# A change to a kernel

A Trainium2 kernel in Tile. Each change is traced through the code before it is run; then its result is given, and at the end why.

## The inputs

From the reference program:

~~~python
kernel_name = 'mk_adaln_d2_jaxref_r8_c41b63'
~~~

The reference program's inputs, by name, type and shape:

~~~text
L0_attn_x: float32 [8, 512, 128]
L0_attn_Wq: float32 [128, 128]
L0_attn_bq: float32 [128]
L0_attn_Aq: float32 [8, 128]
L0_attn_Bq: float32 [128, 8]
L0_attn_Wk: float32 [128, 128]
L0_attn_bk: float32 [128]
L0_attn_Ak: float32 [8, 128]
L0_attn_Bk: float32 [128, 8]
L0_attn_Wv: float32 [128, 128]
L0_attn_bv: float32 [128]
L0_attn_Av: float32 [8, 128]
L0_attn_Bv: float32 [128, 8]
L0_attn_Wo: float32 [128, 128]
L0_attn_bo: float32 [128]
L0_attn_Ao: float32 [8, 128]
L0_attn_Bo: float32 [128, 8]
L0_ffn_w_router: float32 [8, 128]
L0_ffn_W1: float32 [8, 512, 128]
L0_ffn_b1: float32 [8, 512]
L0_ffn_W2: float32 [8, 128, 512]
L0_ffn_b2: float32 [8, 128]
L0_ffn_Ws1: float32 [512, 128]
L0_ffn_bs1: float32 [512]
L0_ffn_Ws2: float32 [128, 512]
L0_ffn_bs2: float32 [128]
L0_c: float32 [8, 128]
L0_wmod: float32 [128, 768]
L1_attn_conv_w: float32 [128, 1, 4]
L1_attn_conv_b: float32 [128]
L1_attn_Win: float32 [128, 80]
L1_attn_b_in: float32 [80]
L1_attn_Wout: float32 [16, 128]
L1_attn_b_out: float32 [128]
L1_attn_A_log: float32 [16]
L1_ffn_dw_kernel: float32 [128, 1, 3]
L1_ffn_dw_bias: float32 [128]
L1_ffn_pw_w: float32 [128, 128]
L1_ffn_pw_b: float32 [128]
L1_ffn_router_w: float32 [8, 128]
L1_ffn_router_b: float32 [8]
L1_ffn_expert_w: float32 [8, 128, 128]
L1_ffn_expert_b: float32 [8, 128]
L1_ffn_out_w: float32 [128, 128]
L1_ffn_out_b: float32 [128]
L1_ffn_norm_w: float32 [128]
L1_ffn_ff_down_w: float32 [32, 128]
L1_ffn_ff_down_b: float32 [32]
L1_ffn_ff_up_w: float32 [128, 32]
L1_ffn_ff_up_b: float32 [128]
L1_c: float32 [8, 128]
L1_wmod: float32 [128, 768]
~~~

## The kernel

This version passes the check below. Parts that the changes do not touch are left out, as marked.

~~~python
import math
from contextlib import ExitStack
import concourse.bass as bass
import concourse.tile as tile
from concourse import mybir
from concourse.masks import make_identity
from concourse._compat import with_exitstack
from concourse.bass import IndirectOffsetOnAxis
FP = mybir.dt.float32
I32 = mybir.dt.int32
U32 = mybir.dt.uint32
AF = mybir.ActivationFunctionType
ALU = mybir.AluOpType
AX = mybir.AxisListType
PSUM = bass.MemoryType.PSUM
B, S, D = 8, 512, 128
P = 128
NC4 = S // P
NT = B * NC4
NE, NF = 8, 4
# ... lines 21 to 28 left out
CAP = tuple(n * S for n in PB)
NBLK = tuple(2 * n * S // BLK + NE - 1 for n in PB)
# ... lines 31 to 34 left out
for _name, _w in (
    ("bq", 1), ("bk", 1), ("bv", 1), ("bo", 1), ("bs2", 1), ("conv_b", 1), ("b_out", 1), ("dw_bias", 1),
    ("pw_b", 1), ("out_b", 1), ("norm_w", 1), ("ff_up_b", 1),
# ... lines 38 to 41 left out
NCOLS = _n
class InOrder:
    def __init__(self, engine, pin):
        self.engine, self.pin = engine, pin
    def __getattr__(self, name):
        call = getattr(self.engine, name)
        return lambda *args, **kwargs: self.pin(call(*args, **kwargs))
@with_exitstack
def tile_adaln_two_blocks(
    ctx: ExitStack,
    tc: tile.TileContext,
    x_in: bass.AP,
    pcols: bass.AP,
    wqkvo: bass.AP,
    lora: bass.AP,
    wmod: bass.AP,
    wrout: bass.AP,
    w1t: bass.AP,
    w2t: bass.AP,
    b2: bass.AP,
    win: bass.AP,
    ssm: bass.AP,
    l1w: bass.AP,
    rb: bass.AP,
    fdt: bass.AP,
    fut: bass.AP,
    fdb: bass.AP,
    out: bass.AP,
):
    nc = tc.nc
    pin = tc.keep_in_program_order
    V, A, G, Q = (InOrder(e, pin) for e in (nc.vector, nc.scalar, nc.gpsimd, nc.sync))
    T = nc.tensor
    const = ctx.enter_context(tc.tile_pool(name="const", bufs=1))
    stat = ctx.enter_context(tc.tile_pool(name="stat", bufs=4))
    def ct(shape, name):
        return const.tile(shape, FP, tag=name, name=name)
    pc = ct([P, NCOLS], "pc")
    Q.dma_start(out=pc, in_=pcols)
    xs = [ct([P, NC4, D], f"x{b}") for b in range(B)]
    def load_x(b):
        Q.dma_start(out=xs[b], in_=x_in[b].rearrange("(c p) d -> p c d", p=P))
    load_x(0)
    ident = ct([P, P], "ident")
    make_identity(nc, ident)
    wrout_sb = ct([P, 2, NE], "wrout_sb")
    b2_sb = ct([NE + 1, D], "b2_sb")
    ws1 = ct([P, NF * P], "ws1")
    ws2 = ct([P, NF, D], "ws2")
    win_sb = ct([P, 80], "win_sb")
    ssm_sb = ct([16, 6 + D], "ssm_sb")
# ... lines 93 to 100 stand in the diff
        c_bs2 = COLS["bs2"][0]
        Q.dma_start(out=b2_sb[NE : NE + 1, :], in_=pcols[:, c_bs2 : c_bs2 + 1].rearrange("p o -> o p"))
        Q.dma_start(out=ws1, in_=w1t[:, NE, :])
        Q.dma_start(out=ws2, in_=w2t[:, NE, :, :])
        Q.dma_start(out=win_sb, in_=win)
        Q.dma_start(out=ssm_sb, in_=ssm)
# ... lines 107 to 114 stand in the diff
    tri = ct([P, NE, NE], "tri")
    V.memset(tri, 0.0)
    for e in range(1, NE):
        V.memset(tri[:, e, 0:e], 1.0)
    ones = ct([P, P], "ones")
    V.memset(ones, 1.0)
    before = ct([P, P], "before")
    V.tensor_tensor_scan(before, ones, ident, 0.0, ALU.mult, ALU.add)
    V.tensor_sub(before, before, ident)
    count = ct([P, NBLK[0]], "count")
    V.tensor_tensor_scan(count, ones[:, 0 : NBLK[0]], ones[:, 0 : NBLK[0]], 0.0, ALU.mult, ALU.add)
    V.tensor_scalar(count, count, -1.0, None, ALU.add)
    mhalf = ct([P, NC4], "mhalf")
    V.memset(mhalf, -0.5)
    heads = ident.rearrange("p (j m d) -> p m j d", j=4, m=4, d=HD)
    mask = ct([P, 4], "mask")
    V.tensor_reduce(mask, heads, AX.XY, ALU.add)
    spare = ct([P, 4], "spare")
    V.tensor_reduce(spare, heads[:, :, :, 0], AX.X, ALU.add)
    zero = ct([P, 1], "zero")
    V.memset(zero, 0.0)
    zeros = ct([P, P], "zeros")
    V.memset(zeros, 0.0)
    mpads = []
    for m in range(4):
        mp = ct([P, NC4, P], f"mpad{m}")
        G.memset(mp, 0.0)
        mpads.append(mp)
    wqk = ct([P, 4, D], "wqk")
    bqs = ct([P, 1], "bqs")
    boe = ct([P, 1], "boe")
    sc_t = ct([P, 16], "silu_c")
    mod0 = ct([P, 6, B], "mod0")
    mod1 = ct([P, 6, B], "mod1")
    ga_rows = ct([P, B, D], "ga_rows")
    gab_rows = ct([P, B, D], "gab_rows")
    sb_rows = ct([P, B, D], "sb_rows")
    cb_rows = ct([P, B, D], "cb_rows")
    def new_stats(name):
        return ct([P, NT, 2], f"mv_{name}"), ct([P, NT], f"rstd_{name}")
    def stats(xap, mv, b):
        for c in range(NC4):
            st = stat.tile([P, 6], FP, tag="bnst", name="bnst")
            V.bn_stats(st, xap[:, c, :])
            V.bn_aggr(mv[:, b * NC4 + c, :], st)
    def modulate(dst, pt, mod, ks, kc, b):
        A.activation(
            dst,
            pt.rearrange("p c t -> p (c t)"),
            AF.Identity,
            bias=mod[:, ks, b : b + 1],
            scale=mod[:, kc, b : b + 1],
        )
    def folded(out, src):
        lead, n = list(src.shape[1:-1]), src.shape[-1]
        flat_n = math.prod(lead)
        names = "abc"[: len(lead)]
        sizes = dict(zip(names, lead))
        while n > 1:
            n //= 2
            if n > 1:
                dst = stat.tile([P, NC4 * NE * n], FP, tag=f"fold{n}", name=f"fold{n}", bufs=1)[:, 0 : flat_n * n]
                dst = dst.rearrange(f"p ({' '.join(names)} n) -> p {' '.join(names)} n", n=n, **sizes)
            else:
                dst = out.unsqueeze(len(lead) + 1)
            cut = (slice(None),) * (1 + len(lead))
            G.tensor_tensor(dst, src[cut + (slice(0, n),)], src[cut + (slice(n, 2 * n),)], ALU.add)
            src = dst
    def ranks(p, pool, on):
        shape = [P, NC4, NE, NE]
        pj = p.unsqueeze(2).to_broadcast(shape)
        pe = p.unsqueeze(3).to_broadcast(shape)
        gt = pool.tile(shape, FP, tag="rk_gt", name="rk_gt", bufs=1)
        eq = pool.tile(shape, FP, tag="rk_eq", name="rk_eq", bufs=1)
        V.tensor_tensor(gt, pj, pe, ALU.is_gt)
        V.tensor_tensor(eq, pj, pe, ALU.is_equal)
        G.tensor_tensor(eq, eq, tri.unsqueeze(1).to_broadcast(shape), ALU.mult)
# ... lines 192 to 198 left out
    def bc8(t):
        return t.unsqueeze(2).to_broadcast([P, NC4, NE])
    def root_begin(r, var, eps, scale=None, on=None):
        on = on or V
        v = stat.tile([P, NC4], FP, tag="var4", name="var4", bufs=8)
# ... lines 204 to 209 left out
    def root_end(r, v, on=None):
        on = on or V
        if on is V:
            q = stat.tile([P, NC4], FP, tag="var4", name="q4", bufs=8)
# ... lines 214 to 224 left out
    g_rows = [dram.tile([NE, S], FP, tag=f"g_rows{b}", name=f"g_rows{b}") for b in range(B)]
    m_rows = [dram.tile([B, D], FP, tag=f"m_rows{k}", name=f"m_rows{k}") for k in range(9)]
    h_chan = [dram.tile([P, S], FP, tag=f"h_chan{b}", name=f"h_chan{b}") for b in range(B)]
# ... lines 228 to 235 left out
    with tc.tile_pool(name="at", bufs=2) as at, tc.tile_pool(name="sc", bufs=4, space=PSUM) as psc, tc.tile_pool(
        name="mx", bufs=2, space=PSUM
    ) as pmx:
# ... lines 239 to 246 left out
        def pair(name):
            return pmx.tile([P, 2, S], FP, tag="mx", name=name)
        def bank(name):
            return psc.tile([P, NC4, P], FP, tag="sc", name=name)
        def flat(ps):
            return ps.rearrange("p c t -> p (c t)")
        def early(shape, name):
            return ate.tile([shape[0], S], FP, tag="es", name=name, bufs=ES)[:, 0 : shape[1]]
        wq_sb = early([P, S], "wq_sb")
        A.dma_start(out=wq_sb, in_=wqkvo.rearrange("p n d -> p (n d)"))
        lora_sb = [early([8, S], f"lora{i}") for i in range(2)]
# ... lines 258 to 260 left out
        for layer in range(2):
            parts = []
            for c0 in range(0, 6 * D, S):
                w = min(S, 6 * D - c0)
                t = early([P, w], f"wmod{layer}")
                Q.dma_start(out=t, in_=wmod[:, layer, c0 : c0 + w])
# ... lines 267 to 272 left out
        def silu_c():
            A.activation(sc_t, col("c0", 0, 16), AF.Silu)
        def modulation(layer, mod):
            pmv = flat(bank("pm0"))
# ... lines 277 to 289 left out
        def clamp(mod, scale):
            for k in (2, 5):
                g = mod[:, k, :]
                mag = stat.tile([P, B], FP, tag="mag", name="mag")
# ... lines 294 to 299 left out
        def low_rank():
            pl = bank("plr")
            for n in range(4):
                q = slice(n * D, (n + 1) * D)
                pin(T.matmul(pl[:, n, :], lhsT=lora_sb[0][:, q], rhs=lora_sb[1][:, q], start=True, stop=True))
            V.scalar_tensor_tensor(
                wqk.rearrange("p n d -> p (n d)"), flat(pl), LORA_SCALE, wq_sb, ALU.mult, ALU.add
            )
            V.tensor_scalar(bqs, col("bq"), QSCALE, None, ALU.mult)
        gab = ct([P, B], "gab")
        def out_bias():
            pe = bank("pe0")
            pin(T.matmul(pe[:, 0, 0:1], lhsT=wqk[:, 3, :], rhs=col("bv"), start=True, stop=True))
            V.tensor_add(boe, pe[:, 0, 0:1], col("bo"))
            V.tensor_scalar(gab, mod0[:, 2, :], boe, None, ALU.mult)
        def mod_rows(src, n):
            pg = bank("prow")
# ... lines 317 to 319 left out
            Q.dma_start(out=m_rows[n], in_=row)
        def mod_rows_in(dst, n):
            Q.dma_start(out=dst, in_=m_rows[n].partition_broadcast(P))
        batch, group, es_of, part_of = {}, {}, {}, {}
        def load_stats(b, c):
            st = stat.tile([P, 6], FP, tag="bnst", name="bnst")
# ... lines 326 to 333 left out
        def keep_busy(n):
            ps = bank("idle")
            for _ in range(n):
                pin(T.matmul(ps[:, 0, :], lhsT=ident, rhs=ident, start=True, stop=True))
        def load_batch(b, step):
            if step == 0:
                xh = ate.tile([P, NC4, D], FP, tag="xh", name="xh")
                for c in range(NC4):
                    i = b * NC4 + c
                    (V if b == 0 else G).tensor_scalar(
                        xh[:, c, :], xs[b][:, c, :], mv1[:, i, 0:1], rs1[:, i : i + 1], ALU.subtract, ALU.mult
                    )
                batch[b] = {"xh": xh}
            elif step == 1:
                G.tensor_tensor(xs[b], xs[b], gab_rows[:, b : b + 1, :].to_broadcast([P, NC4, D]), ALU.add)
            else:
                xh = batch[b].pop("xh")
                pt = bank("ptn")
                for c in range(NC4):
                    pin(T.transpose(pt[:, c, :], xh[:, c, :], ident))
                ht = ate.tile([P, S], FP, tag="ht", name="ht")
                modulate(ht, pt, mod0, 0, 1, b)
                batch[b]["ht"] = ht
        def project_batch(b, step):
            d = batch[b]
            if step == 0:
# ... lines 360 to 362 left out
                d["q"] = ate.tile([P, S], FP, tag="qf", name="qf", bufs=2)
                A.activation(d["q"], ps[:, 0, :], AF.Identity, bias=bqs, scale=QSCALE)
            else:
                d["k"] = ate.tile([P, S], FP, tag="kf", name="kf", bufs=2)
                A.activation(d["k"], d.pop("ps")[:, 1, :], AF.Identity, bias=col("bk"))
        def values(b):
            ht = batch[b]["ht"]
            ps = bank("pv")
# ... lines 371 to 376 left out
            A.copy(
                vaugs[b % 2].rearrange("p c h r -> p (c h) r")[:, :, 0:HD],
                flat(ps).rearrange("p (c d) -> p c d", d=HD),
            )
        def split(g):
            b, m = g // 4, g % 4
            sp = (m + 1) % 4
            qt = ate.tile([P, S], FP, tag="qt", name="qt", bufs=3)
            kt = ate.tile([P, S], FP, tag="kt", name="kt", bufs=3)
            (V if g == 0 else G).tensor_scalar(qt, batch[b]["q"], mask[:, m : m + 1], zero, ALU.mult, ALU.add)
            G.tensor_scalar(kt, batch[b]["k"], mask[:, m : m + 1], spare[:, sp : sp + 1], ALU.mult, ALU.add)
            group[g] = (qt, kt)
        def maxima(u, half):
# ... lines 390 to 404 left out
            mp = mpads[g % 4][:, qc, :].rearrange("p (j r) -> p j r", r=32)
            return lambda: V.tensor_reduce(mp[:, 2 * half : 2 * half + 2, r0], pm, AX.X, ALU.max)
        def maxima_first(u):
# ... lines 408 to 411 left out
            banks = [pm[:, 0, :], pm[:, 1, :], flat(bank("pm")), flat(bank("pm"))]
# ... lines 413 to 419 left out
            mp = mpads[g % 4][:, qc, :].rearrange("p (j r) -> p j r", r=32)
# ... lines 421 to 423 left out
        def max_done(g):
            qt, _ = group[g]
            pt = bank("pmt")
            for c in range(NC4):
                pin(T.transpose(pt[:, c, :], mpads[g % 4][:, c, :], ident))
            V.scalar_tensor_tensor(qt, flat(pt), -1.0, qt, ALU.mult, ALU.add)
        def scores(t, half):
# ... lines 431 to 433 left out
            for i in range(2):
                j = 2 * half + i
                r = 32 * j
                ps = flat(bank("ps"))
# ... lines 438 to 444 left out
        def exps(t, found):
            for j, ps in found:
                es = ate.tile([P, S], FP, tag="es", name="es", bufs=ES)
                A.activation(es, ps, AF.Exp)
                es_of[t, j] = es
        def weigh(g, qc):
            b, m = g // 4, g % 4
            q = slice(P * qc, P * qc + P)
            ps = bank("av")
# ... lines 454 to 467 left out
        def normalise(g):
            b, m = g // 4, g % 4
            part = part_of.pop(g)
            pt = bank("ppt")
# ... lines 472 to 476 left out
            rd = stat.tile([P, NC4, 4], FP, tag="rd", name="rd")
            V.reciprocal(rd, p4[:, :, :, HD])
            o4 = batch[b]["o"].rearrange("p c (j m d) -> p c j m d", j=4, m=4)[:, :, :, m, :]
            V.tensor_tensor(o4, p4[:, :, :, 0:HD], rd.unsqueeze(3).to_broadcast([P, NC4, 4, HD]), ALU.mult)
        def channels_back(b):
            o = batch[b]["o"]
            pt = bank("pot")
            for c in range(NC4):
                pin(T.transpose(pt[:, c, :], o[:, c, :], ident))
            ot = at.tile([P, S], FP, tag="ot", name="ot", bufs=1)
            A.copy(ot, flat(pt))
# ... lines 488 to 490 left out
        def out_proj(b):
            d = batch.pop(b)
            py = bank("py")
# ... lines 494 to 496 left out
        def out_stats(b, c):
            st = stat.tile([P, 6], FP, tag="bnst", name="bnst")
            V.bn_stats(st, xs[b][:, c, :])
            V.bn_aggr(mv2[:, b * NC4 + c, :], st)
        after = {}
# ... lines 502 to 540 left out
        for h in range(2):
            def kept(shape, name, kind=FP):
                return kp.tile(shape, kind, tag=f"{name}{h}", name=f"{name}{h}")
            half[h] = {
                "probs": kept([P, PC[h], NE], "probs"),
                "gate": kept([P, PC[h], NE + 1], "gate"),
# ... lines 547 to 554 left out
                "bias": kept([P, NBLK[h], NF], "bias"),
# ... lines 556 to 558 left out
            G.memset(half[h]["gate"][:, :, NE : NE + 1], 1.0)
        chosen = {}
        def tokens(b, step):
            toks = half[home(b)[0]]["tok"]
            if step == 0:
                r4, m4 = rs2[:, b * NC4 : (b + 1) * NC4], mv2[:, b * NC4 : (b + 1) * NC4, :]
                root_end(r4, root_begin(r4, m4[:, :, 1], 1e-5, on=G), on=G)
                nm = chosen["nm"] = stat.tile([P, NC4], FP, tag="nm", name="nm")
                G.tensor_tensor(nm, m4[:, :, 0], r4, ALU.mult)
                G.tensor_scalar(nm, nm, -1.0, None, ALU.mult)
            elif step <= NC4:
# ... lines 570 to 572 left out
                A.activation(
# ... lines 574 to 576 left out
                    bias=chosen["nm"][:, c : c + 1],
                    scale=rs2[:, b * NC4 + c : b * NC4 + c + 1],
                )
            else:
                tok = toks[b]
                G.tensor_tensor(tok, tok, cb_rows[:, b : b + 1, :].to_broadcast([P, NC4, D]), ALU.mult)
                G.tensor_tensor(tok, tok, sb_rows[:, b : b + 1, :].to_broadcast([P, NC4, D]), ALU.add)
        def turn(b):
            tok = half[home(b)[0]]["tok"][b]
            pt = bank("ptf")
            for c in range(NC4):
                pin(T.transpose(pt[:, c, :], tok[:, c, :], ident))
            hf = fr.tile([P, S], FP, tag="hf", name="hf", bufs=1)
            A.copy(hf, flat(pt))
            Q.dma_start(out=h_chan[b], in_=hf)
            half[home(b)[0]]["hf"] = hf
        def route(b):
            h, j = home(b)
            hh, i4 = half[h], slice(NC4 * j, NC4 * j + NC4)
            pl = bank("pl")
# ... lines 597 to 603 left out
        def choose(b, step):
            h, j = home(b)
            hh, i4 = half[h], slice(NC4 * j, NC4 * j + NC4)
            pr = hh["probs"][:, i4, :]
            if step == 0:
                mx = stat.tile([P, NC4], FP, tag="mx4", name="mx4")
                V.tensor_reduce(mx, pr, AX.X, ALU.max)
                G.tensor_tensor(pr, pr, bc8(mx), ALU.subtract)
            elif step == 1:
                A.activation(pr, pr, AF.Exp)
            elif step == 2:
                sm = stat.tile([P, NC4], FP, tag="sm4", name="sm4")
# ... lines 616 to 620 left out
            else:
# ... lines 622 to 627 left out
                G.tensor_tensor(hh["gate"][:, i4, 0:NE], sel, pr, ALU.mult)
                tmp = fr.tile([P, 2, NC4, NE], FP, tag="tmp", name="tmp")
                G.tensor_tensor(tmp, which, pr.unsqueeze(1).to_broadcast([P, 2, NC4, NE]), ALU.mult)
                folded(hh["gates"][:, :, i4], tmp)
        def place(b, step):
            h, j = home(b)
            hh, i4 = half[h], slice(NC4 * j, NC4 * j + NC4)
            if step == 0:
                sel = chosen[b]
                ps = bank("pcount")
# ... lines 638 to 651 left out
            else:
                inc = chosen.pop("inc")
                tmp = fr.tile([P, 2, NC4, NE], FP, tag="tmp", name="tmp")
                at_e = inc.rearrange("p e c -> p c e").unsqueeze(1).to_broadcast([P, 2, NC4, NE])
# ... lines 656 to 672 left out
        def table(h, step):
# ... lines 674 to 677 left out
            if step == 0:
                own = stat.tile([P, NE], FP, tag="own", name="own")
                V.scalar_tensor_tensor(own, count[:, 0:NE], -float(CAP[h]), hh["next"], ALU.mult, ALU.add)
                cmp = tt(NE * j, "cmp").rearrange("p (e j) -> p e j", j=j)
                steps = stat.tile([P, CAP[0] // BLK], FP, tag="steps", name="steps")[:, 0:j]
                V.tensor_scalar(steps, count[:, 0:j], float(BLK), None, ALU.mult)
                V.tensor_tensor(
                    cmp,
                    own.unsqueeze(2).to_broadcast([P, NE, j]),
                    steps.unsqueeze(1).to_broadcast([P, NE, j]),
                    ALU.is_gt,
                )
                ends = stat.tile([P, NE], FP, tag="ends", name="ends")
                V.tensor_reduce(ends, cmp, AX.X, ALU.add)
                cmp = tt(NE * NE, "cmp").rearrange("p (e j) -> p e j", j=NE)
                V.tensor_tensor(cmp, ends.unsqueeze(1).to_broadcast([P, NE, NE]), tri, ALU.mult)
                ahead = stat.tile([P, NE], FP, tag="ahead", name="ahead")
# ... lines 695 to 699 left out
            elif step == 1:
                cmb = blocks["cmb"] = tt(n * NE, "cmb").rearrange("p (n e) -> p n e", e=NE)
                V.tensor_tensor(
                    cmb,
                    count[:, 0:n].unsqueeze(2).to_broadcast(shape),
                    blocks.pop("ends").unsqueeze(1).to_broadcast(shape),
# ... lines 706 to 710 left out
                V.tensor_copy(hh["of"], of)
                V.tensor_tensor(
                    cmb, of.unsqueeze(2).to_broadcast(shape), count[:, 0:NE].unsqueeze(1).to_broadcast(shape), ALU.is_equal
                )
            elif step == 2:
                wide = tt(n * NE, "wide").rearrange("p (n e) -> p n e", e=NE)
                V.tensor_tensor(wide, blocks["cmb"], hh["shift"].unsqueeze(1).to_broadcast(shape), ALU.mult)
                row0 = tt(n, "of")
                V.tensor_reduce(row0, wide, AX.X, ALU.add)
                V.scalar_tensor_tensor(row0, count[:, 0:n], float(BLK), row0, ALU.mult, ALU.subtract)
                V.tensor_scalar(row0, row0, float(NE * CAP[h] - BLK), None, ALU.min)
                V.tensor_copy(hh["row0"], row0)
            else:
                f = step - 3
                wide = tt(n * NE, "wide").rearrange("p (n e) -> p n e", e=NE)
                b1 = col("b1", 0, NE * NF).rearrange("p (e f) -> p f e", f=NF)
                G.tensor_tensor(wide, blocks["cmb"], b1[:, f : f + 1, :].to_broadcast(shape), ALU.mult)
                folded(hh["bias"][:, :, f], wide)
        def rows_back(h):
# ... lines 730 to 733 left out
            V.tensor_tensor(
                tmp, hh["which"], hh["shift"].unsqueeze(1).unsqueeze(1).to_broadcast(shape), ALU.mult
            )
            yr = stat.tile([P, 2, PC[0]], FP, tag="yr", name="yr", bufs=1)[:, :, 0 : PC[h]]
            V.tensor_reduce(yr, tmp, AX.X, ALU.add)
            V.tensor_tensor(hh["yrows"], yr, hh["xrows"], ALU.add)
        def fill(h, i, n):
            wide = x_rows[h].rearrange("(p r) d -> p (r d)", p=P).rearrange("p (k s) -> p k s", s=P)
            Q.dma_start(out=wide[:, i : i + n, :], in_=zeros.unsqueeze(1).to_broadcast([P, n, P]))
# ... lines 743 to 770 left out
        def when(t, do, *args):
            events.setdefault(t, []).append(lambda: do(*args))
        def lt(shape, name, tag=None, bufs=1):
            return lw.tile(shape, FP, tag=tag or name, name=name, bufs=bufs)
        def b4(b):
            return slice(NC4 * b, NC4 * b + NC4)
        shared, turned = {}, {}
        def routed(h, i):
            def locate(it):
                it["e"], it["r"] = (
                    nc.values_load(
# ... lines 782 to 785 left out
                        skip_runtime_bounds_check_because="held to the last one by a minimum",
# ... lines 787 to 789 left out
            def fetch(it):
# ... lines 791 to 793 left out
                Q.dma_start(out=it["xg"], in_=x_rows[h][bass.ds(it["r"], BLK), :].rearrange("(c p) d -> p c d", p=P))
            def fetch_1(it):
                it["w1"] = fr.tile([P, NF * P], FP, tag="w1b", name="w1b", bufs=3)
                Q.dma_start(out=it["w1"], in_=w1t[:, bass.ds(it["e"], 1), :].rearrange("p o f -> p (o f)"))
            def fetch_2(it):
                it["w2"] = fr.tile([P, NF, D], FP, tag="w2b", name="w2b", bufs=3)
                Q.dma_start(
# ... lines 801 to 803 left out
            def turn_in(it):
                ps = bank("pxt")
# ... lines 806 to 808 left out
                V.tensor_copy(it["x"], flat(ps)[:, 0:BLK])
            def leave(it, py):
                yb = fw.tile([P, 2, D], FP, tag="yb", name="yb", bufs=3)
                A.copy(yb, py[:, 0:2, :])
                Q.dma_start(
                    out=y_rows[h][BLK * i : BLK * (i + 1), :].rearrange("(c p) d -> p c d", p=P), in_=yb
                )
            return {
# ... lines 817 to 823 left out
                "bias": lambda f: half[h]["bias"][:, i, f : f + 1],
            }
        def everyone(b, i):
            h, j = home(b)
            hh = half[h]
            def fetch(it):
                if i == 0:
                    turned[b] = fw.tile([P, S], FP, tag="hl", name="hl", bufs=3)
                    Q.dma_start(out=turned[b], in_=h_chan[b])
                it["w1"], it["w2"] = ws1, ws2
                it["x"] = turned[b][:, BLK * i : BLK * (i + 1)]
            def turn_in(it):
                pg = bank("pgt")
                c0 = NC4 * j + 2 * i
                for c in range(2):
                    pin(T.transpose(pg[0 : NE + 1, c, :], hh["gate"][:, c0 + c, :], ident))
                it["gt"] = fw.tile([NE + 1, BLK], FP, tag="gt", name="gt", bufs=4)
                V.tensor_copy(it["gt"], flat(pg)[0 : NE + 1, 0:BLK])
            def first(it, py):
                for c in range(2):
                    pin(
                        T.matmul(
# ... lines 846 to 850 left out
                            skip_group_check=True,
# ... lines 852 to 857 left out
            it = {
# ... lines 859 to 863 left out
                "bias": lambda f: col("bs1", f),
# ... lines 865 to 868 left out
        def up(it):
# ... lines 870 to 873 left out
            for f in range(NF):
                A.activation(it["hid"][:, f, :], ph[:, f, :], AF.Gelu_apprx_tanh, bias=it["bias"](f))
        def down(it):
            py = bank("pyb")
            it["first"](py)
            for c in range(2):
                for f in range(NF):
                    pin(
                        T.matmul(
# ... lines 883 to 887 left out
                            skip_group_check=("shared" in it),
# ... lines 889 to 905 left out
        def combine(b, step):
# ... lines 907 to 919 left out
            else:
                gathered.pop(b)
                V.tensor_tensor(acc, acc, sb_rows[:, b : b + 1, :].to_broadcast([P, NC4, D]), ALU.mult)
                V.tensor_tensor(xs[b], xs[b], acc, ALU.add)
        def two_stats(b, mv, i):
            for c in (2 * i, 2 * i + 1):
                st = stat.tile([P, 6], FP, tag="bnst", name="bnst")
# ... lines 927 to 929 left out
        def rows_out(src, n):
            pg = bank("prow")
            pin(T.matmul(pg[0:B, 0, :], lhsT=src, rhs=ident, start=True, stop=True))
            row = lt([P, S], "mrow", tag="gt1", bufs=2)[0:B, 0:D]
            A.copy(row, pg[0:B, 0, :])
            Q.dma_start(out=m_rows[n], in_=row)
        def rows_in(dst, n):
            for k, d in enumerate(dst):
                w = B // len(dst)
                Q.dma_start(out=d, in_=m_rows[n][w * k : w * k + w, :].partition_broadcast(P))
        def scaled_rows(k, c, n):
            g = stat.tile([P, B], FP, tag="mag", name="gcol")
            V.tensor_scalar(g, mod1[:, k, :], col(c), None, ALU.mult)
            rows_out(g, n)
        def states_1():
            rep = lt([16, 8, 16], "rep")
            V.tensor_copy(rep, ident[0:16, 0:16].unsqueeze(1).to_broadcast([16, 8, 16]))
            pr = flat(bank("prep"))
            pin(
                T.matmul(
                    pr[:, 0 : 6 + D], lhsT=rep.rearrange("n b m -> n (b m)"), rhs=ssm_sb, start=True, stop=True
                )
            )
            sr = k1["sr"] = lt([P, 6 + D], "sr")
            V.tensor_copy(sr, pr[:, 0 : 6 + D])
            hm = lt([P, 2], "hm")
            V.tensor_reduce(hm, ident.rearrange("p (s h n) -> p h s n", h=2, n=16), AX.XY, ALU.add)
            wop = k1["wop"] = lt([P, 2, D], "wop")
            for h in range(2):
                V.tensor_scalar(wop[:, h, :], sr[:, 6:], hm[:, h : h + 1], None, ALU.mult)
            bias = k1["bias"] = lt([P, 3], "sbias")
            V.tensor_copy(bias[:, 0:1], sr[:, 1:2])
            V.tensor_add(bias[:, 1:3], sr[:, 2:5:2], sr[:, 3:6:2])
            V.tensor_scalar(bias[:, 1:3], bias[:, 1:3], 0.5, None, ALU.mult)
            wip = k1["wip"] = lt([P, 3, 2, 32], "wip")
            V.memset(wip, 0.0)
            for h in range(2):
                c = slice(16 * h, 16 * h + 16)
                V.tensor_copy(wip[:, 0, h, c], win_sb[:, 0:16])
                for k in (1, 2):
                    two = win_sb[:, 32 * k - 16 : 32 * k + 16].rearrange("p (n two) -> p n two", two=2)
                    V.tensor_add(wip[:, k, h, c], two[:, :, 0], two[:, :, 1])
                    V.tensor_scalar(wip[:, k, h, c], wip[:, k, h, c], 0.5, None, ALU.mult)
        def states_2():
            sr = k1["sr"]
            an = k1["an"] = lt([P, 1], "an")
            A.activation(an, sr[:, 0:1], AF.Exp)
            V.tensor_scalar(an, an, -1.0, None, ALU.mult)
            small = k1["small"] = lt([P, 1], "small")
            V.tensor_scalar(small, an, -A_EPS, None, ALU.is_gt)
            large = lt([P, 1], "large")
            V.tensor_scalar(large, small, -1.0, 1.0, ALU.mult, ALU.add)
            asm = k1["asm"] = lt([P, 1], "asm")
            V.tensor_mul(asm, an, small)
            inva = k1["inva"] = lt([P, 1], "inva")
            V.scalar_tensor_tensor(inva, an, large, small, ALU.mult, ALU.add)
            V.reciprocal(inva, inva)
            V.tensor_mul(inva, inva, large)
        def pointwise():
            pwk = k1["pwk"] = lt([P, 3, D], "pwk")
            for t in range(3):
                V.tensor_scalar(pwk[:, t, :], l1w_sb[:, 0, :], col("dw_k", t), None, ALU.mult)
            pp = flat(bank("ppb"))
            pin(T.matmul(pp[:, 0:1], lhsT=l1w_sb[:, 0, :], rhs=col("dw_bias"), start=True, stop=True))
# ... lines 994 to 1001 stand in the diff
        def centre(b, mv, rs, v):
            r = rs[:, b4(b)]
            root_end(r, v)
            nm = stat.tile([P, NC4], FP, tag="nm", name="nm")
            V.scalar_tensor_tensor(nm, mv[:, b4(b), 0], -1.0, r, ALU.mult, ALU.mult)
            xh = lt([P, NC4, D], "xh", bufs=2)
            for c in range(NC4):
                A.activation(
                    xh[:, c, :], xs[b][:, c, :], AF.Identity, bias=nm[:, c : c + 1], scale=r[:, c : c + 1]
                )
            return xh
        def channels(b, xh, ks, kc, lead, tail):
            hq = lt([P, S + 2], "hq", bufs=3)
            if lead:
                G.memset(hq[:, 0:lead], 0.0)
            if tail:
                G.memset(hq[:, lead + S : lead + S + tail], 0.0)
            pt = bank("ptn")
            for c in range(NC4):
                pin(T.transpose(pt[:, c, :], xh[:, c, :], ident))
            modulate(hq[:, lead : lead + S], pt, mod1, ks, kc, b)
            return hq
        GROUPS = ((0, 1, 2, 3), (4, 5), (6, 7))
        def place_in_group(b):
            h = next(h for h, g in enumerate(GROUPS) if b in g)
            j = GROUPS[h].index(b)
            return h, slice(32 * (j // 2), 32 * (j // 2) + 32), j % 2
        def ssm_root(b):
            held["v3", b] = root_begin(rs3[:, b4(b)], mv3[:, b4(b), 1], 1e-5)
        def ssm_centre(b):
            held["xh", b] = centre(b, mv3, rs3, held.pop(("v3", b)))
        def ssm_bias(b):
            G.tensor_tensor(xs[b], xs[b], gab_rows[:, b : b + 1, :].to_broadcast([P, NC4, D]), ALU.add)
        def ssm_channels(b):
            held["hp", b] = channels(b, held.pop(("xh", b)), 0, 1, 1, 1)
        def ssm_conv(b, step):
            hp, n = held["hp", b], S - 1
            if step == 0:
                xc = held["xc", b] = lt([P, S], "xc", bufs=2)
                G.memset(xc[:, n:S], 0.0)
                V.tensor_scalar(xc[:, 0:n], hp[:, 0:n], col("conv_w", 0), col("conv_b"), ALU.mult, ALU.add)
            xc = held["xc", b]
            for k in (2 * step, 2 * step + 1):
                if k > 0:
                    V.scalar_tensor_tensor(
                        xc[:, 0:n], hp[:, k : k + n], col("conv_w", k), xc[:, 0:n], ALU.mult, ALU.add
                    )
            if step == 1:
                held.pop(("hp", b))
        def ssm_project(h, s):
            if s == 0:
                for name in ("dl", "bi", "ci"):
                    held[name] = lt([P, S], name)[0 : 16 * len(GROUPS[h]), :]
            ps = flat(bank("pj"))
# ... lines 1056 to 1067 left out
            A.activation(
                held["dl"][32 * s : 32 * s + 32, :], ps[0:32, :], AF.Identity, bias=k1["bias"][32 * s : 32 * s + 32, 0:1]
# ... lines 1070 to 1072 left out
        def chained(h, name, tag=None):
            held[name] = lt([P, S], name, tag=tag)[0 : 16 * len(GROUPS[h]), :]
# ... lines 1075 to 1077 left out
        def chain_1(h, step):
            if step == 0:
                A.activation(chained(h, "u"), held["dl"], AF.Abs)
            else:
                u = held["u"]
                A.activation(u, u, AF.Exp, scale=-1.0)
                A.activation(u, u, AF.Ln, bias=ones[0 : 16 * len(GROUPS[h]), 0:1])
# ... lines 1085 to 1096 left out
        def chain_3(h, step):
            if step == 0:
                bs = chained(h, "bs", "da")
                V.tensor_scalar(bs, held["ab"], -1.0, of_states(h, "inva"), ALU.add, ALU.mult)
            else:
                bs = held["bs"]
                V.tensor_add(bs, bs, held["ts"])
                V.scalar_tensor_tensor(bs, held["bi"], of_states(h, "bias", 1), bs, ALU.add, ALU.mult)
        def chain_4(h):
            hh, ci = held["u"], held["ci"]
            V.tensor_tensor_scan(hh, held["ab"], held["bs"], 0.0, ALU.mult, ALU.add)
            V.scalar_tensor_tensor(ci, ci, of_states(h, "bias", 2), hh, ALU.add, ALU.mult)
# ... lines 1109 to 1113 left out
        def ssm_out(b):
            _, r, _ = place_in_group(b)
            wo = held.pop(("wo", b))
            py = bank("py1")
# ... lines 1118 to 1124 left out
        x1s, ffn, last = {}, {}, B - 1
# ... lines 1126 to 1131 left out
        def ffn_pointwise(b):
            hq = held.pop(("hq", b))
            pw = flat(bank("pw"))
            for t in range(3):
                pin(T.matmul(pw, lhsT=k1["pwk"][:, t, :], rhs=hq[:, t : t + S], start=(t == 0), stop=(t == 2)))
            x1 = flat(lt([P, NC4, D], "x1", tag="sh", bufs=B))
            if b in GROUPS[0]:
                th = lt([P, S], "th", tag="gt1", bufs=2)
                A.activation(th, pw, AF.Tanh, bias=k1["pwb2"], scale=0.5)
                V.tensor_scalar(x1, pw, k1["pwb"], 0.5, ALU.add, ALU.mult)
                V.scalar_tensor_tensor(x1, th, 1.0, x1, ALU.add, ALU.mult)
            else:
                A.activation(x1, pw, AF.Silu, bias=k1["pwb"])
            G.tensor_tensor(x1, hq[:, 2 : S + 2], x1, ALU.add)
            x1s[b] = x1
        def ffn_logits(b):
            x1 = x1s[b]
            pl = bank("pl1")
# ... lines 1150 to 1155 left out
            lg = stat.tile([P, NC4, NE], FP, tag="prob", name="lg")
            V.tensor_tensor(lg, pl[:, :, 0:NE], rb_sb.unsqueeze(1).to_broadcast([P, NC4, NE]), ALU.add)
            ffn[b] = {"lg": lg}
        def ffn_ranks(b):
            lg = ffn[b]["lg"]
            shape = [P, NC4, NE, NE]
            pj, pe = lg.unsqueeze(2).to_broadcast(shape), lg.unsqueeze(3).to_broadcast(shape)
            gt = ffn[b]["gt"] = lw.tile(shape, FP, tag="rk_gt", name="rk_gt", bufs=2)
            eq = ffn[b]["eq"] = lw.tile(shape, FP, tag="rk_eq", name="rk_eq", bufs=2)
            V.tensor_tensor(eq, pj, pe, ALU.is_equal)
            G.tensor_tensor(eq, eq, tri.unsqueeze(1).to_broadcast(shape), ALU.mult)
            V.tensor_tensor(gt, pj, pe, ALU.is_gt)
        def ffn_chosen(b):
            f = ffn[b]
            lg, gt = f["lg"], f.pop("gt")
            V.tensor_tensor(gt, gt, f.pop("eq"), ALU.add)
            rk = f["rk"] = lt([P, NC4, NE], "rk", bufs=4)
            V.tensor_reduce(rk, gt, AX.X, ALU.add)
            z = f["z"] = lt([P, NC4, NE], "z", bufs=4)
            V.scalar_tensor_tensor(z, rk, 2.0, lg, ALU.is_lt, ALU.mult)
            sm = stat.tile([P, NC4], FP, tag="sm4", name="sm4")
            V.tensor_reduce(sm, z, AX.X, ALU.add)
            V.scalar_tensor_tensor(z, lg, 2.0, bc8(sm), ALU.mult, ALU.subtract)
        def ffn_tanh(b):
            A.activation(ffn[b]["z"], ffn[b]["z"], AF.Tanh, scale=0.5)
        def ffn_gates(b):
            f = ffn[b]
            z, rk = f.pop("z"), f.pop("rk")
            V.tensor_scalar(z, z, 1.0, 0.5, ALU.add, ALU.mult)
            gate = f["gate"] = stat.tile([P, NC4, NE], FP, tag="gate1", name="gate1")
            V.scalar_tensor_tensor(gate, rk, 2.0, z, ALU.is_lt, ALU.mult)
        def ffn_gates_out(b):
            pg = flat(bank("pgt1"))
            for c in range(NC4):
                pin(T.transpose(pg[0:NE, c * P : (c + 1) * P], ffn[b]["gate"][:, c, :], ident))
            gt = lt([NE, S], "gt1", bufs=2)
            A.copy(gt, pg[0:NE, :])
            Q.dma_start(out=g_rows[b], in_=gt)
        def ffn_spread(b, i):
            g = ffn[b].setdefault("g", [])
            gb = er.tile([P, 2, S], FP, tag="gb", name="gb", bufs=5)
            Q.dma_start(out=gb, in_=g_rows[b][2 * i : 2 * i + 2, :].partition_broadcast(P))
            g.append(gb)
        def sums_of(b):
            return 4 if 4 <= b < B - 1 else 1
        def ffn_residual(b):
            f = ffn[b]
            xb = ek.tile([P, S], FP, tag="x1b", name="x1b", bufs=2)
            A.activation(xb, x1s[b], AF.Identity, bias=col("out_b"))
            f["xb"] = xb
        def add_up(b, x, w, start, stop):
            for c in range(NC4):
                pin(
                    T.matmul(
                        ffn[b]["r"][:, c, :],
                        lhsT=x[:, c * P : (c + 1) * P],
                        rhs=w,
                        start=(start and c == 0),
                        stop=stop,
                        skip_group_check=True,
                    )
                )
        def expert_in(b, e):
            pe = flat(bank("pe"))
            pin(T.matmul(pe, lhsT=l1w_sb[:, 2 + e, :], rhs=x1s[b], start=True, stop=True))
# ... lines 1221 to 1226 stand in the diff
            on = G if b < 4 and e % 2 else V
            on.tensor_tensor(t, f.pop(("ye", e)), f["g"][e // 2][:, e % 2, :], ALU.mult)
            n = 1
            while 2 * n <= sums_of(b) and (e + 1) % (2 * n) == 0:
                G.tensor_tensor(t, f.pop(("t", e - n)), t, ALU.add)
                n *= 2
        def sum_begin(b):
            f = ffn[b]
            f["r"] = pair("r").rearrange("p a (c d) -> p (a c) d", d=D)[:, 0:NC4, :]
            add_up(b, f.pop("xb"), ident, True, False)
        def expert_sum(b, e):
            f = ffn[b]
            if ("t", e) in f:
                add_up(b, f.pop(("t", e)), l1w_sb[:, 1, :], False, e == NE - 1)
        def rms_squares(b):
# ... lines 1242 to 1249 stand in the diff
            f = ffn[b]
            f["rr"] = stat.tile([P, NC4], FP, tag="rr4", name="rr4")
            f["v"] = root_begin(f["rr"], f["ss"], 1e-6, 1.0 / D)
        def rms_scale(b):
            f = ffn[b]
            root_end(f["rr"], f["v"])
            h2 = f["h2"] = ek.tile([P, NC4, D], FP, tag="h2", name="h2", bufs=1)
            for c in range(NC4):
                if b == last and c % 2:
                    V.tensor_scalar(h2[:, c, :], f["r"][:, c, :], f["rr"][:, c : c + 1], None, ALU.mult)
                else:
# ... lines 1261 to 1268 stand in the diff
            for c in range(NC4):
                pin(T.transpose(pt[:, c, :], f["h2"][:, c, :], ident))
            f["h2t"] = flat(lt([P, NC4, D], "h2t", tag="sh", bufs=B))
# ... lines 1272 to 1296 stand in the diff
            for cs in (slice(0, 2), slice(2, 4)) if b == last else (slice(0, 4),):
                V.tensor_add(xs[b][:, cs, :], xs[b][:, cs, :], pu[:, cs, :])
                Q.dma_start(out=to[:, cs, :], in_=xs[b][:, cs, :])
        work = [routed(0, i) for i in range(NBLK[0])]
        work += [everyone(b, i) for b in range(PB[0]) for i in range(BLK // P)]
        work += [routed(1, i) for i in range(NBLK[1])]
        work += [everyone(b, i) for b in range(PB[0], B) for i in range(BLK // P)]
        n = len(work)
        for (do, *args), t in zip(steps, (7, 9, 9, 10, 10, 11, 12, *range(13, 30))):
            when(t, do, last, *args)
        for i in range(TABLE):
            when(22 + i, table, 1, i)
        when(21, rows_back, 0)
        when(29, rows_back, 1)
        when(6, rows_out, mod1[:, 2, :], 4)
        when(7, scaled_rows, 2, "b_out", 5)
        when(9, rows_in, [ga_rows], 4)
        when(11, rows_in, [gab_rows], 5)
        when(12, rows_out, mod1[:, 5, :], 6)
        when(13, rows_out, mod0[:, 5, :], 7)
        when(15, rows_in, mpads[0:2], 6)
        when(17, rows_in, [sb_rows], 7)
        when(23, states_1)
        when(26, states_2)
        when(28, pointwise)
        def later(t, us):
            while us > 0:
                us -= 4.0 if t < n else 2.2
                t += 1
            return t
        def chain(h, t, lags):
            steps = ((chain_1, 0), (chain_1, 1), (chain_2, 0), (chain_2, 1), (chain_3, 0), (chain_3, 1), (chain_4,))
            for (do, *args), i in zip(steps, lags):
                when(t + i, do, h, *args)
        out_at = {}
        def lead_in(b, t, lags=None):
            when(t, ssm_out, b)
            for i in range(2):
                when(later(t, 2 * i + 1) if t >= n else t, two_stats, b, mv4, i)
            out_at[b] = t + (lags[-1] if lags else later(t, 36) - t)
            lags = lags or [later(t, us) - t for us in (4, 8, 12, 16, 22, 24, 28, 30, 32, 36)]
            for do, i in zip(
                (
                    ffn_root, ffn_centre, ffn_channels, ffn_pointwise, ffn_logits,
                    ffn_ranks, ffn_chosen, ffn_tanh, ffn_gates, ffn_gates_out,
                ),
                lags,
            ):
                when(t + i, do, b)
        base = [n + NE * b + (3 if b > 5 else 0) for b in range(B)]
        for b in range(B):
            t = base[b]
            for e in range(NE):
                when(t + e, expert_in, b, e)
        for b in range(B):
            t = base[b]
            for e in range(NE):
                when(t + e + 3, expert_gate, b, e)
            when(max(t - 1, n), ffn_residual, b)
            every = sums_of(b)
            lag = 4 if b == last else 5 if every == 1 else 6
            when(t + every - 1 + lag, sum_begin, b)
            for e in range(every - 1, NE, every):
                when(t + e + lag, expert_sum, b, e)
            late = t + NE - 1 + lag
            when(late + 1, rms_squares, b)
            when(late + 2, rms_root, b)
            when(late + (4 if b < last else 3), rms_scale, b)
            when(late + (6 if b < last else 4), rms_turn, b)
        for bs, t in ((range(4), base[5] + NE), (range(4, 7), base[6] + 20), ((7,), base[7] + 16)):
            for b in bs:
                when(t, ff_down, b)
                when(t + 1 + (b - bs[0]), ff_up, b)
        t0 = NBLK[0] + 1
        for k in range(2 * PC[0]):
            when(t0 + (3 * k) // 10, gather, k // 8, k % 8)
        for b, ts in enumerate(
            (
                (36, 37, 38, 39, 40, 41, 47),
                (38, 39, 40, 41, 42, 43, 48),
                (41, 42, 43, 44, 45, 46, 49),
                (42, 43, 44, 45, 46, 47, 50),
                (47, 48, 49, 50, 51, 52, 54),
                (50, 51, 52, 53, 54, 57, 58),
            )
        ):
            for c in range(NC4):
                when(ts[0], combine, b, c)
            when(ts[1], combine, b, NC4)
            for i in range(2):
                when(ts[1], two_stats, b, mv3, i)
            when(ts[2], ssm_root, b)
            when(ts[3], ssm_centre, b)
            when(ts[4], ssm_channels, b)
            for i in range(2):
                when(ts[5], ssm_conv, b, i)
            when(ts[6], ssm_bias, b)
        when(44, ssm_project, 0, 0)
        when(48, ssm_project, 0, 1)
        when(51, out_weights, 0)
        chain(0, 49, (0, 0, 1, 1, 2, 2, 3))
        for b in GROUPS[0]:
            lead_in(b, 53 + b, (1, 1, 2, 3, 5, 5, 6, 6, 7, 8))
        when(59, ssm_project, 1, 0)
        for k in range(2 * PC[1]):
            when(n - 3 + k // 3 if k < 8 else n - 5 + k, gather, PB[0] + k // 8, k % 8)
        when(n + 3, out_weights, 1)
        chain(1, n, (0, 1, 2, 4, 6, 7, 8))
        lead_in(4, n + 9)
        lead_in(5, n + 13)
        for b, t in ((6, n + 6), (7, n + 10)):
            for c in range(NC4):
                when(t + c, combine, b, c)
            when(t + 4, combine, b, NC4)
            for i in range(2):
                when(t + 5 + i, two_stats, b, mv3, i)
                when(t + 12 + i, ssm_conv, b, i)
            when(t + 7, ssm_root, b)
            when(t + 9, ssm_centre, b)
            when(t + 10, ssm_bias, b)
            when(t + 11, ssm_channels, b)
        when(n + 16, out_weights, 2)
        when(n + 24, ssm_project, 2, 0)
        chain(2, n + 25, (0, 1, 2, 3, 5, 6, 7))
        lead_in(6, n + 33)
        lead_in(7, n + 40)
        for b in range(B):
            for i in range(NE // 2):
                when(max(base[b] - 3 + 2 * i, n, out_at[b] + 1), ffn_spread, b, i)
# ... lines 1426 to 1442 left out
        for i in range(n + 1):
# ... lines 1444 to 1451 left out
            if i < n:
                up(work[i])
# ... lines 1454 to 1463 left out
        ek_cm = tc.tile_pool(name="ek", bufs=1, reuse_waits="tile")
        ek = ek_cm.__enter__()
# ... lines 1466 to 1473 left out
def kernel(**inputs):
# ... lines 1475 to 1486 left out
    columns = {
        "bq": q("bq"), "bk": q("bk"), "bv": q("bv"), "bo": q("bo"), "bs2": f("bs2"), "conv_b": s("conv_b"),
        "b_out": s("b_out"), "dw_bias": g("dw_bias"), "pw_b": g("pw_b"), "out_b": g("out_b"),
        "norm_w": g("norm_w"), "ff_up_b": g("ff_up_b"), "b1": f("b1").reshape(NE * NF, P).T,
# ... lines 1491 to 1494 left out
    arrays = {
# ... lines 1496 to 1512 left out
        "fut": g("ff_up_w").T,
        "fdb": g("ff_down_b")[:, None],
# ... lines 1515 to 1521 left out
    args.append(nc.dram_tensor("out_0", (B, S, D), FP, kind="ExternalOutput").ap())
# ... lines 1523 to 1526 left out
~~~

## The check

Each version is built for the chip and then run in the instruction-level simulator with its race detector on. The run must end, and the outputs must be finite and agree with the reference within bounds. A version can fail by a data race, a semaphore race, a deadlock, NaN or inf, wrong values, a read of memory that it has not written, or a refusal by the build. The simulator fills memory that was never written with NaN and refuses most reads of bytes that still belong to an earlier tile. Tile gives a tile its slot at its first write; tiles of one tag take their slots in the order in which the code first writes them, while other ready work may be reordered; a deadlock over slots is found when the kernel is built. The race detector takes semaphore waits and drains, with what follows from them, as order. Queue order serves between TensorE's matmuls and transposes, except in the row-tile case below; on another engine it does not order a compute instruction's write after an earlier compute instruction's read, whatever the distance. It also counts as data races, when nothing orders them, two engines on one PSUM bank and 32-partition quadrant, reads included; two matmuls from different row tiles of one tiling mode into one bank and quadrant; and two Pool instructions in which different Q7 cores both read or both write the same 16 partitions, the cores being counted from each operand's start partition. A wait on an engine's compute instruction covers its earlier compute instructions. Most reads of SBUF or PSUM bytes last written under another tensor's name are refused, padding included.

## Change 1, to the kernel above

~~~diff
--- before.py
+++ after.py
@@ -93,8 +93,8 @@
     l1w_sb = ct([P, 10, D], "l1w_sb")
     rb_sb = ct([P, NE], "rb_sb")
     fdt_sb = ct([P, 32], "fdt_sb")
-    fut_sb = ct([32, D], "fut_sb")
-    fdb_sb = ct([32, 1], "fdb_sb")
+    fut_sb = ct([P, D], "fut_sb")
+    fdb_sb = ct([P, 1], "fdb_sb")
     def load_later():
         Q.dma_start(out=wrout_sb, in_=wrout)
         Q.dma_start(out=b2_sb[0:NE, :], in_=b2)
@@ -107,8 +107,9 @@
         Q.dma_start(out=l1w_sb, in_=l1w)
         Q.dma_start(out=rb_sb, in_=rb.partition_broadcast(P))
         Q.dma_start(out=fdt_sb, in_=fdt)
-        Q.dma_start(out=fut_sb, in_=fut)
-        Q.dma_start(out=fdb_sb, in_=fdb)
+        for j in range(4):
+            Q.dma_start(out=fut_sb[32 * j : 32 * j + 32, :], in_=fut)
+            Q.dma_start(out=fdb_sb[32 * j : 32 * j + 32, :], in_=fdb)
     def col(name, i=0, n=1):
         a = COLS[name][0] + i
         return pc[:, a : a + n]
@@ -994,8 +995,9 @@
             pwb = k1["pwb"] = lt([P, 1], "pwb")
             V.tensor_add(pwb, pp[:, 0:1], col("pw_b"))
             pd = bank("pdb")
-            pin(T.matmul(pd[0:32, 0, 0:1], lhsT=fdt_sb, rhs=col("ff_up_b"), start=True, stop=True))
-            V.tensor_tensor(fdb_sb, fdb_sb, pd[0:32, 0, 0:1], ALU.subtract)
+            for j in range(4):
+                pin(T.matmul(pd[32 * j : 32 * j + 32, 0, 0:1], lhsT=fdt_sb, rhs=col("ff_up_b"), start=True, stop=True))
+            V.tensor_tensor(fdb_sb, fdb_sb, pd[:, 0, 0:1], ALU.subtract)
             pwb2 = k1["pwb2"] = lt([P, 1], "pwb2")
             V.tensor_scalar(pwb2, pwb, 0.5, None, ALU.mult)
         held = {}
@@ -1221,6 +1223,8 @@
             ye = ek.tile([P, S], FP, tag="ye", name="ye", bufs=5)
             A.activation(ye, pe, AF.Silu, bias=col("eb", e))
             ffn[b]["ye", e] = ye
+            if (b, e) == (last, NE - 1):
+                A.activation(stat.tile([P, 1], FP, tag="tb", name="tb"), zero, AF.Gelu)
         def expert_gate(b, e):
             f = ffn[b]
             t = f["t", e] = er.tile([P, S], FP, tag="t", name="t", bufs=5)
@@ -1242,8 +1246,6 @@
             f = ffn[b]
             f["ss"] = stat.tile([P, NC4], FP, tag="ss4", name="ss4")
             sq = ek.tile([P, D], FP, tag="sq", name="sq", bufs=1)
-            if b == last:
-                A.activation(sq[:, 0:1], zero, AF.Gelu)
             for c in range(NC4):
                 A.activation(sq, f["r"][:, c, :], AF.Square, accum_out=f["ss"][:, c : c + 1])
         def rms_root(b):
@@ -1261,8 +1263,8 @@
                     A.activation(h2[:, c, :], f["r"][:, c, :], AF.Copy, scale=f["rr"][:, c : c + 1])
             f["diag"] = ek.tile([P, D], FP, tag="diag", name="diag", bufs=4)
             G.tensor_scalar(f["diag"], ident, mod1[:, 5, b : b + 1], None, ALU.mult)
-            f["up"] = ek.tile([32, D], FP, tag="futg", name="futg", bufs=4)
-            G.tensor_tensor(f["up"], fut_sb, mpads[b // 4][0:32, b % 4, :], ALU.mult)
+            f["up"] = ek.tile([P, D], FP, tag="futg", name="futg", bufs=4)
+            G.tensor_tensor(f["up"], fut_sb, mpads[b // 4][:, b % 4, :], ALU.mult)
         def rms_turn(b):
             f = ffn[b]
             pt = bank("ph2")
@@ -1272,25 +1274,25 @@
             A.activation(f["h2t"], flat(pt), AF.Identity, scale=col("norm_w"), bias=col("ff_up_b"))
         def ff_down(b):
             f = ffn[b]
-            pf = flat(bank("pf"))
-            pin(T.matmul(pf[0:32, :], lhsT=fdt_sb, rhs=f["h2t"], start=True, stop=True))
-            f["ff"] = ek.tile([32, S], FP, tag="ff", name="ff", bufs=4)
-            A.activation(f["ff"], pf[0:32, :], AF.Gelu, bias=fdb_sb)
+            pf = bank("pf")[:, 0, :]
+            for j in range(NC4):
+                q = slice(j * P, (j + 1) * P)
+                pin(T.matmul(pf[32 * j : 32 * j + 32, :], lhsT=fdt_sb, rhs=f["h2t"][:, q], start=True, stop=True))
+            f["ff"] = ek.tile([P, P], FP, tag="ff", name="ff", bufs=4)
+            A.activation(f["ff"], pf, AF.Gelu, bias=fdb_sb)
         def ff_up(b):
             f = ffn[b]
             pu = bank("pu")
             for c in range(NC4):
-                q = slice(c * P, (c + 1) * P)
+                q, g = slice(c * P, (c + 1) * P), slice(32 * c, 32 * c + 32)
                 pin(
                     T.matmul(
                         pu[:, c, :], lhsT=f["h2t"][:, q], rhs=f["diag"], start=(c == 0), stop=False, skip_group_check=True
                     )
                 )
-            for c in range(NC4):
-                q = slice(c * P, (c + 1) * P)
                 pin(
                     T.matmul(
-                        pu[:, c, :], lhsT=f["ff"][:, q], rhs=f["up"], start=False, stop=True, skip_group_check=True
+                        pu[:, c, :], lhsT=f["ff"][g, :], rhs=f["up"][g, :], start=False, stop=True, skip_group_check=True
                     )
                 )
             to = out[b].rearrange("(c p) d -> p c d", p=P)
~~~

### Trace

1. Diff, hunk by hunk.
- `fut_sb` goes from [32, D] to [P, D], and `fdb_sb` from [32, 1] to [P, 1] (pool `const`).
- `load_later`: one DMA each becomes four, into partitions 32j..32j+31.
- `pointwise`: four matmuls into `pd[32 * j : 32 * j + 32, 0, 0:1]`, then a 128-partition subtraction.
- `expert_in`: a dummy Gelu into a new `stat` tag `tb`, once, at b = 7, e = 7.
- `rms_squares`: the dummy Gelu into `sq[:, 0:1]` goes.
- `rms_scale`: `futg` becomes [P, D], reading all partitions of `mpads[b // 4]`.
- `ff_down`: four matmuls on 32-partition column tiles into columns 0..127 of a `sc` bank; `ff` goes from [32, S] to [P, P].
- `ff_up`: two loops merge; the second matmul takes K = 32 operands at partitions 32c.

2. Are all replicated constant bytes written? For j = 0..3 the DMAs fill `fut_sb[0:32]`, `[32:64]`, `[64:96]`, `[96:128]`, and likewise `fdb_sb`. Source `fut` is `ff_up_w` transposed, and the old whole-tile load into [32, D] fixes its shape; `fdb` matches [32, 1]. The four destinations are disjoint, so no two DMAs write one byte, and Tile tracks each write for the later reader. Every byte has a writer under its own name.

3. Space. A [32, D] tile reserves 512 bytes on every partition, so widening `fut_sb`, `fdb_sb` and `futg` adds none. `ff` falls from 2048 to 512 bytes per slot, 4 slots. `tb` adds four tiny slots to `stat`, 128 bytes if padded to 32. The full total cannot be formed from the printed lines; the growth is small.

4. `pointwise`. Each `pd` matmul has lhsT `fdt_sb` [128, 32] and rhs [128, 1], so K = 128, M = 32, output starting at 0, 32, 64, 96. Does a second `start=True` wipe the first? The Trainium skill's PSUM page says the clearing covers the bank only on the quadrants written, so j = 1 clears quadrant 1 and leaves quadrant 0. All four use the full row span and differ only in column tile, and they write disjoint quadrants, so no row-tile conflict arises. The subtraction reads `pd[:, 0, 0:1]`, 128 written words, as its only PSUM input, with `fdb_sb` [P, 1] matching. Each partition 32j+f gets fdb[f] minus the same product.

5. Dummy Gelu. `A.activation(stat.tile([P, 1], ...), zero, AF.Gelu)` reads `zero`, set once by `V.memset(zero, 0.0)`, and writes a tile nobody reads. One first write with 4 slots cannot wait on a holder from the printed lines. The function only changes table residency; a value cannot depend on it. In `rms_squares`, `sq` now gets its first write from the first `Square`, a full [P, D] write; removing the earlier write takes no reader's producer away.

6. `rms_scale`. Are partitions 32..127 of `mpads` filled with the scale rows? `when(15, rows_in, mpads[0:2], 6)` gives w = 4, and each DMA is `m_rows[6][4k : 4k+4].partition_broadcast(P)` into the whole [P, 4, P] tile. So `mpads[b // 4][:, b % 4, :]` holds row b on every partition. For b = 0 that is mpads[0][:, 0], for b = 5 mpads[1][:, 1], for b = 7 mpads[1][:, 3]. GpSimd now uses all eight cores instead of two; its operands and those of the neighbouring `diag` instruction start at partition 0, so each core keeps its own 16 partitions.

7. `ff_down`. `pf = bank("pf")[:, 0, :]` is [P, 128]. j = 0 writes partitions 0..31 from tokens 0..127; j = 2 writes 64..95 from 256..383; j = 3 writes 96..127 from 384..511. Column tiles in disjoint quadrants again, each with its own zero region. The activation reads exactly those 128 x 128 words, into `ff` [P, P], with bias `fdb_sb` [P, 1]. So ff[32j+f, t] equals the old ff[f, 128j+t].

8. `ff_up` values. For c, lhsT `ff[32c:32c+32, :]` has K = 32, M = 128; rhs `up[32c:32c+32, :]` has K = 32, N = 128. Both operands start at the same partition, one of 0/32/64/96. The product for tokens of chunk c matches the old `ff[:, q]` by `up`.

9. `ff_up` accumulation bits. The order is: full c=0 (start), row tile 0 into columns 0..127, full c=1, row tile 32 into 128..255, and so on. Only the first clears the bank. The row tile at c = 0 finds bits set and adds; full c = 1 finds clear bits in its columns and overwrites, then its row tile adds. c = 3 ends the same way. No partial sum is lost.

10. `ff_up` ordering. Do row tiles 0, 32, 64, 96 write one bank and all four quadrants with nothing between? The outputs `pu[:, c, :]` do share the bank, and two such matmuls of one tiling mode count as a race if unordered. In the old two-loop form they would stand back to back. Here each pair is separated by `lhsT=f["h2t"][:, q], rhs=f["diag"]`, K = 128, which occupies all four row groups. Row tile 0 precedes full c=1 on shared rows 0..31, and full c=1 precedes row tile 32 on shared rows 32..63. Full and row-tile matmuls are not distinct row tiles of one mode, so queue order serves for each link, and the chain orders the outer two. All are pinned, so the scheduler cannot bring them together.

11. Across batches, consecutive `ff_up` calls take different `pu` tiles, two live tiles never share a bank, and each begins with a full matmul. `V.tensor_add` reads `pu` after Tile's dependency on the TensorE writes; for b = 7 the two halves read the same finished bank. A wait on the last row tile covers the earlier matmuls.

12. Weighing. Values, shapes, written bytes and bits all agree. The riskiest access is the K = 32 matmul at partitions 32c into the shared `pu` bank; the interleaved full-array matmul closes it, provided the detector takes that chain as order. The forecast is a pass, with a PSUM race between row tiles as the main alternative.

Verdict before the run: it passes the check (chance of passing: 77 in 100).

### Result

The version failed with a data race.

~~~text
PsumBankConflict: PSUM bank conflict (core 0): PE WRITE(pu_12391) and the earlier PE WRITE(pu_12391) both use PSUM bank 2, partitions 0-31, and nothing orders them: the earlier instruction is PE instruction #4980 and engine PE is only synchronized with PE instructions through #4959. PSUM collision: two Tensor Engine matmuls from different row tiles (stationary operands at SBUF partitions 0 and 32, tiling mode 32x128) write the same PSUM bank quadrant (partitions 0-127 and 0-127) without ordering. The PE array runs different row tiles of one tiling mode concurrently; on trn2 this is NRT error 1004 (PSUM_COLLISION) at 4 or more fp32 columns per matmul and silently wrong sums at 1-2 columns.
Prior Instruction I-12393 :  PE Matmult out=[dt.float32@pu_12391_set:[[512, 128], [1, 128]]] in=[dt.float32@futg_11586_set:[[128, 32], [1, 128]], dt.float32@ff_12334_set:[[128, 32], [1, 128]]] start_tensor_calc=False stop_tensor_calc=True tile_size=(32, 128) tile_position=(0, 0) 
Current Instruction I-12395 :  PE Matmult out=[dt.float32@pu_12391_set+128:[[512, 128], [1, 128]]] in=[dt.float32@futg_11586_set+4096:[[128, 32], [1, 128]], dt.float32@ff_12334_set+4096:[[128, 32], [1, 128]]] start_tensor_calc=False stop_tensor_calc=True tile_size=(32, 128) tile_position=(32, 0) 
~~~

## Trying a fix

The message names two matmuls on `pu_12391`: the earlier one has operands at SBUF partition 0 and writes columns 0..127, the current one has operands at partition 32 and starts at word 128. Both run in mode 32x128 and write one bank and all four quadrants. Their source is `lhsT=f["ff"][g, :], rhs=f["up"][g, :]` in `ff_up`, for c = 0 and c = 1. Step 10 relied on the `diag` matmul between them, but PE is synchronized only through #4959 while the earlier one is #4980, so queue order through it does not count. A repair has to keep the packed `ff` and drop the row tiles. With `up` block diagonal, [P, NC4, D], one K = 128 matmul gives every chunk exactly its own 32 products. The column tiles in `pointwise` and `ff_down` write disjoint quadrants from one row tile and can stay.

~~~diff
--- before.py
+++ after.py
@@ -133,4 +133,6 @@
     spare = ct([P, 4], "spare")
     V.tensor_reduce(spare, heads[:, :, :, 0], AX.X, ALU.add)
+    quarter = ct([P, NC4], "quarter")
+    V.tensor_reduce(quarter, ident.rearrange("p (j r) -> p j r", r=32), AX.X, ALU.add)
     zero = ct([P, 1], "zero")
     V.memset(zero, 0.0)
@@ -1264,6 +1266,9 @@
             f["diag"] = ek.tile([P, D], FP, tag="diag", name="diag", bufs=4)
             G.tensor_scalar(f["diag"], ident, mod1[:, 5, b : b + 1], None, ALU.mult)
-            f["up"] = ek.tile([P, D], FP, tag="futg", name="futg", bufs=4)
-            G.tensor_tensor(f["up"], fut_sb, mpads[b // 4][:, b % 4, :], ALU.mult)
+            f["up"] = ek.tile([P, NC4, D], FP, tag="futg", name="futg", bufs=4)
+            shape = [P, NC4, D]
+            g2 = mpads[b // 4][:, b % 4 : b % 4 + 1, :].to_broadcast(shape)
+            G.tensor_tensor(f["up"], fut_sb.unsqueeze(1).to_broadcast(shape), g2, ALU.mult)
+            G.tensor_tensor(f["up"], f["up"], quarter.unsqueeze(2).to_broadcast(shape), ALU.mult)
         def rms_turn(b):
             f = ffn[b]
@@ -1285,5 +1290,5 @@
             pu = bank("pu")
             for c in range(NC4):
-                q, g = slice(c * P, (c + 1) * P), slice(32 * c, 32 * c + 32)
+                q = slice(c * P, (c + 1) * P)
                 pin(
                     T.matmul(
@@ -1291,9 +1296,5 @@
                     )
                 )
-                pin(
-                    T.matmul(
-                        pu[:, c, :], lhsT=f["ff"][g, :], rhs=f["up"][g, :], start=False, stop=True, skip_group_check=True
-                    )
-                )
+            pin(T.matmul(flat(pu), lhsT=f["ff"], rhs=flat(f["up"]), start=False, stop=True, skip_group_check=True))
             to = out[b].rearrange("(c p) d -> p c d", p=P)
             for cs in (slice(0, 2), slice(2, 4)) if b == last else (slice(0, 4),):
~~~

Every matmul into `pu` now uses all 128 rows, so no row tile remains there. The last one adds 512 columns onto bits that the four `diag` matmuls set. `futg` grows by 6144 bytes per partition over its four slots, exactly what `ff` gave up against the kernel that passed, and `quarter` adds a few bytes in `const`. The GpSimd operands all start at partition 0. What remains is a tight space total or a second fault hidden so far. Chance of passing: 85 in 100.

The patched version passed the check.

The pass confirms that `pu` without row tiles draws no race and that the masked `up` gives right values; it was not run on a chip. The patch cures the fault: the packed `ff` and 128-partition Gelu stay. It gives up the four K = 32 matmuls, enlarges `futg` to [P, NC4, D] and adds a second GpSimd multiply. The try says that a repair has to drop the row tiles, which is too strong: a wait between the row tiles, or a PSUM bank for each of them, would also meet the rule, though neither was tried. No other printed place needs mending: `pointwise` and `ff_down` keep one row tile each.

## Why change 1 failed

The deciding rule is the check's and the message's: queue order does not serve between matmuls from different row tiles of one tiling mode that write one PSUM bank and quadrant. The Trainium skill's PSUM page agrees that software must order such writes. In the kernel before the change all four matmuls read `f["ff"][:, q]` from partition 0, one row tile, so queue order was enough.

The skill records error 1004 for concurrent writes of this kind, and also that matmuls start and complete in program order. The version was not run on a chip, so whether this pair, with a full matmul between, would do harm there stays open.

The trace in hindsight. Step 10 went wrong. It asked the right question, then closed it with `rhs=f["diag"]`, "K = 128, which occupies all four row groups", and "the chain orders the outer two". It assumed that two queue-order links, row tile 0 to full and full to row tile 32, compose into an order between the two row tiles. The check excepts different row tiles of one tiling mode writing one bank and quadrant from queue order, and only a wait or drain, with what follows from them, counts as order there. The printed loop shows none: `pin` keeps program order, on one queue.

Step 10 did see that the four row tiles share one bank and all its quadrants; setting the check's "except in the row-tile case below" beside that would have left the pair unordered. Step 12's forecast rests on step 10 and falls with it, though it named this race as the alternative. The patched version needs no such chain, because its matmuls into `pu` are all full height.

To carry over. When K < 128 matmuls move to operands at partitions 0, 32, 64 and 96, check that different row tiles of one tiling mode never write one PSUM bank and quadrant unless a semaphore wait or a drain, or what follows from one, orders them; do not count a full-array matmul between them as order in this check.
